# A change to a kernel

A Trainium2 kernel in Tile. Each change is traced through the code before it is run; then its result is given, and at the end why.

## The reference

~~~python
import numpy as np
import jax
import jax.numpy as jnp
def _softmax(x, axis=-1):
    return jax.nn.softmax(x, axis=axis)
def _gelu(x):
    return jax.nn.gelu(x, approximate=True)
def _silu(x):
    return jax.nn.silu(x)
def _sigmoid(x):
    return jax.nn.sigmoid(x)
def _layernorm(x, axis=-1, eps=1e-05):
    m = jnp.mean(x, axis=axis, keepdims=True)
    v = jnp.var(x, axis=axis, keepdims=True)
    return (x - m) / jnp.sqrt(v + eps)
def _scatter_add(tgt, idx, src, axis=0):
    return tgt.at[idx].add(src)
def _segment_sum(src, seg, n):
    return jax.ops.segment_sum(src, seg, n)
kernel_name = 'mk_gnn_resnorm_d1_gnn_r16_4ca5b6'
def setup_inputs(seed: int=0):
    np.random.seed(seed)
    _w = jnp.asarray
    def _rec_inputs():
        import jax
        import jax.numpy as jnp
        _gk = jax.random.key(seed)
        x = -0.0002221 + 1 * jax.random.normal(jax.random.fold_in(_gk, 1), (3125, 768), jnp.float32)
        _s = jax.random.randint(jax.random.fold_in(_gk, 2), (25000,), 0, 3125, jnp.int32)
        _d = jax.random.randint(jax.random.fold_in(_gk, 3), (25000,), 0, 3125, jnp.int32)
        _loop = jnp.arange(3125, dtype=jnp.int32)
        src = jnp.concatenate([_s, _d, _loop])
        dst = jnp.concatenate([_d, _s, _loop])
        _o = jnp.argsort(dst, stable=True)
        src = src[_o]
        dst = dst[_o]
        edge_type_3 = jax.random.randint(jax.random.fold_in(_gk, 12), (53125,), 0, 3, jnp.int32)
        return (x, src, dst, edge_type_3)
    x, src, dst, edge_type_3 = _rec_inputs()
    def _L0_gnn_setup():
        import jax, jax.numpy as jnp
        import numpy as np
        NEG_SLOPE = 0.2
        EPS = 1e-16
        N_NODES = 2048
        N_EDGES = 10000
        DIM = 768
        HEADS1 = 4
        OUT1 = DIM // HEADS1
        HEADS2 = 1
        OUT2 = DIM
        N_REL = 3
        def rgat_conv(x, W, q, k, b, src, dst, etype, heads, out_ch, n_nodes):
            xr = jnp.einsum('nd,rdf->rnf', x, W)
            oi = xr[etype, dst]
            oj = xr[etype, src]
            qi = oi @ q
            kj = oj @ k
            alpha = jax.nn.leaky_relu(qi + kj, NEG_SLOPE)
            m = jax.ops.segment_max(alpha, dst, num_segments=n_nodes)
            e = jnp.exp(alpha - m[dst])
            z = jax.ops.segment_sum(e, dst, num_segments=n_nodes)
            a = e / (z[dst] + EPS)
            msg = (a[:, :, None] * oj.reshape(-1, heads, out_ch)).reshape(-1, heads * out_ch)
            out = jax.ops.segment_sum(msg, dst, num_segments=n_nodes)
            return out + b
        key = jax.random.key(seed)
        ks = jax.random.split(key, 12)
        s = 0.02
        return {'x': jax.random.normal(ks[0], (N_NODES, DIM), dtype=jnp.float32), 'edge_index': jax.random.randint(ks[1], (2, N_EDGES), 0, N_NODES, dtype=jnp.int64), 'edge_type': jax.random.randint(ks[2], (N_EDGES,), 0, N_REL, dtype=jnp.int64), 'W1': jax.random.normal(ks[3], (N_REL, DIM, HEADS1 * OUT1), dtype=jnp.float32) * s, 'q1': jax.random.normal(ks[4], (HEADS1 * OUT1, HEADS1), dtype=jnp.float32) * s, 'k1': jax.random.normal(ks[5], (HEADS1 * OUT1, HEADS1), dtype=jnp.float32) * s, 'b1': jnp.zeros((HEADS1 * OUT1,), dtype=jnp.float32), 'W2': jax.random.normal(ks[6], (N_REL, DIM, HEADS2 * OUT2), dtype=jnp.float32) * s, 'q2': jax.random.normal(ks[7], (HEADS2 * OUT2, HEADS2), dtype=jnp.float32) * s, 'k2': jax.random.normal(ks[8], (HEADS2 * OUT2, HEADS2), dtype=jnp.float32) * s, 'b2': jnp.zeros((HEADS2 * OUT2,), dtype=jnp.float32)}
    _L0_gnn_all = _L0_gnn_setup()
    _L0_gnn_in = {k: v for k, v in _L0_gnn_all.items() if k in ('W1', 'q1', 'k1', 'b1', 'W2', 'q2', 'k2', 'b2')}
    del _L0_gnn_all
    return {'x': x, 'src': src, 'dst': dst, 'edge_type_3': edge_type_3, 'L0_gnn_W1': _L0_gnn_in['W1'], 'L0_gnn_q1': _L0_gnn_in['q1'], 'L0_gnn_k1': _L0_gnn_in['k1'], 'L0_gnn_b1': _L0_gnn_in['b1'], 'L0_gnn_W2': _L0_gnn_in['W2'], 'L0_gnn_q2': _L0_gnn_in['q2'], 'L0_gnn_k2': _L0_gnn_in['k2'], 'L0_gnn_b2': _L0_gnn_in['b2']}
def reference(x, src, dst, edge_type_3, L0_gnn_W1, L0_gnn_q1, L0_gnn_k1, L0_gnn_b1, L0_gnn_W2, L0_gnn_q2, L0_gnn_k2, L0_gnn_b2):
    import jax
    import jax.numpy as jnp
    def _L0_gnn_ref(x, edge_index, edge_type, W1, q1, k1, b1, W2, q2, k2, b2):
        import jax, jax.numpy as jnp
        import numpy as np
        NEG_SLOPE = 0.2
        EPS = 1e-16
        N_NODES = 2048
        N_EDGES = 10000
        DIM = 768
        HEADS1 = 4
        OUT1 = DIM // HEADS1
        HEADS2 = 1
        OUT2 = DIM
        N_REL = 3
        def rgat_conv(x, W, q, k, b, src, dst, etype, heads, out_ch, n_nodes):
            xr = jnp.einsum('nd,rdf->rnf', x, W)
            oi = xr[etype, dst]
            oj = xr[etype, src]
            qi = oi @ q
            kj = oj @ k
            alpha = jax.nn.leaky_relu(qi + kj, NEG_SLOPE)
            m = jax.ops.segment_max(alpha, dst, num_segments=n_nodes)
            e = jnp.exp(alpha - m[dst])
            z = jax.ops.segment_sum(e, dst, num_segments=n_nodes)
            a = e / (z[dst] + EPS)
            msg = (a[:, :, None] * oj.reshape(-1, heads, out_ch)).reshape(-1, heads * out_ch)
            out = jax.ops.segment_sum(msg, dst, num_segments=n_nodes)
            return out + b
        src, dst = (edge_index[0], edge_index[1])
        n = x.shape[0]
        h = rgat_conv(x, W1, q1, k1, b1, src, dst, edge_type, HEADS1, OUT1, n)
        h = jax.nn.elu(h)
        out = rgat_conv(h, W2, q2, k2, b2, src, dst, edge_type, HEADS2, OUT2, n)
        return out
    edge_index = jnp.stack([src, dst])
    x = _layernorm(x + _L0_gnn_ref(x, edge_index, edge_type_3, L0_gnn_W1, L0_gnn_q1, L0_gnn_k1, L0_gnn_b1, L0_gnn_W2, L0_gnn_q2, L0_gnn_k2, L0_gnn_b2), axis=-1)
    return x
_drawn_inputs = setup_inputs
def setup_inputs(seed=0):
    import zlib
    import numpy as np
    out = dict(_drawn_inputs(seed))
    spreads = {'L0_gnn_b1': (0.0, 0.1), 'L0_gnn_b2': (0.0, 0.1)}
    factors = {'L0_gnn_W1': 2.93, 'L0_gnn_q1': 8.0, 'L0_gnn_k1': 8.0, 'L0_gnn_q2': 8.0, 'L0_gnn_k2': 8.0}
    for name, (base, spread) in spreads.items():
        noise = np.random.default_rng([zlib.crc32(name.encode()), seed]).standard_normal(out[name].shape)
        drawn = base * np.exp(spread * noise) if base else spread * noise
        out[name] = jnp.asarray(drawn.astype(out[name].dtype))
    for name, factor in factors.items():
        out[name] = (out[name] * factor).astype(out[name].dtype)
    return out
~~~

## The kernel

This version passes the check below. Parts that the changes do not touch are left out, as marked.

~~~python
from contextlib import ExitStack
import concourse.bass as bass
import concourse.tile as tile
from concourse import mybir
from concourse._compat import with_exitstack
from concourse.masks import make_identity
F32 = mybir.dt.float32
F32R = mybir.dt.float32r
F16 = mybir.dt.float16
BF = mybir.dt.bfloat16
I32 = mybir.dt.int32
AF = mybir.ActivationFunctionType
# ... lines 13 to 17 left out
P = 128
# ... lines 19 to 21 left out
BIG = float(2**100)
# ... lines 23 to 28 left out
SLL = 9
# ... lines 30 to 43 left out
):
    nc = tc.nc
    N, D = x.shape
    R = layers[0]["W"].shape[0]
    E = src.shape[0]
    NB = (N + P - 1) // P
    NP = NB * P
    DT = D // P
    HALF = D // 2
    l1, l2 = layers
    H1 = l1["H"]
    F1 = D // H1
    EP = 125
    ET = E // EP
    assert EP * ET == E and D % P == 0 and H1 == 4 and l2["H"] == 1 and R == 3
    RW = D + 4
    HW = RW // 2
    CW = F1 + 1
    LL = FRONT + E + BACK
    NK = (NB - 1) * SL + SLL
    V, S, G, T = nc.vector, nc.scalar, nc.gpsimd, nc.tensor
    OOB = float(1 << 20)
    dram = ctx.enter_context(tc.tile_pool(name="fdram", bufs=1, space=DRAM))
    keep = ctx.enter_context(tc.tile_pool(name="keep", bufs=1))
# ... lines 68 to 70 left out
    tab1 = dram.tile([NP * R, RW], F32, name="ftab1")
    tab2 = dram.tile([NP * R, RW], F32, name="ftab2")
    kt1 = dram.tile([NP * R, 4], F32, name="kt1")
    xb_d = dram.tile([NP, D], F32, name="xb_d")
    w2_d = dram.tile([R * DT * P, 2 * D], F32, name="w2_d")
    ident = keep.tile([P, P], F32, name="fident")
    make_identity(nc, ident)
    row = keep.tile([P, P], F32, name="frow")
    G.iota(row, pattern=[[1, P]], base=0, channel_multiplier=0, allow_small_or_imprecise_dtypes=True)
    col = keep.tile([P, 1], F32, name="fcol")
    G.iota(col, pattern=[[0, 1]], base=0, channel_multiplier=1, allow_small_or_imprecise_dtypes=True)
    rel3 = keep.tile([P, R, 3], F32, name="rel3")
    for r in range(R):
        V.memset(rel3[:, r, :], float(r))
# ... lines 85 to 90 left out
    pall = keep.tile([P, NB, SL, H1], F32, name="pall")
    q1s = keep.tile([P, NB, H1, R, 3], BF, name="q1s")
    q2s = keep.tile([P, NB, R, 3], BF, name="q2s")
    wkq2 = keep.tile([P, R * DT, 2], F32, name="wkq2")
# ... lines 95 to 102 left out
    class Buffers:
        def __init__(self):
            w = [("W", i) for i in range(R * DT)]
# ... lines 106 to 108 left out
        def __getitem__(self, key):
            t = share[self.at[key]]
            return t if key[0] == "row" else t[:, :D]
        def want(self, *key):
            self.waiting.insert(0, key)
            self.go()
        def free(self, *key):
            self.spare.append(self.at.pop(key))
            self.go()
        def go(self):
            while self.waiting and self.spare:
                key = self.waiting.pop(0)
                self.at[key] = self.spare.pop(0)
# ... lines 122 to 129 left out
    def prepare(work, bank, wide, half):
        def tile_(dt):
            return work.tile([EP, ET], dt, name="e", bufs=6)
        di, si, ti = tile_(I32), tile_(I32), tile_(I32)
        for t, a in ((di, dst), (si, src), (ti, etype)):
            nc.scalar.dma_start(t, a.rearrange("(p t) -> p t", p=EP))
        cnt = work.tile([EP, 32], F32, name="cnt")
        V.memset(cnt, 0.0)
        pad = work.tile([P, 4, BACK // P], F32, name="pad")
        padb = work.tile([P, BACK // P], BF, name="padb")
        front = work.tile([P, 4, FRONT // P], F32, name="front")
        V.memset(pad[:, 0:3], 8192.0 * BIG)
        V.memset(pad[:, 3], -BIG)
        V.memset(front, -BIG)
# ... lines 144 to 149 stand in the diff
        dB = tile_(F32)
        V.tensor_scalar(dB, di, BIG, None, op0=ALU.mult)
        store(ed_d[1], dB)
        for a, lo_, n in ((front, 0, FRONT), (pad, FRONT + E, BACK)):
            G.dma_start(ed_d[:, lo_:lo_ + n].rearrange("r (p k) -> p r k", p=P), a)
            G.dma_start(dr_d[0, lo_:lo_ + n].rearrange("(p k) -> p k", p=P), padb[:, :n // P])
        blk = tile_(I32)
        V.tensor_single_scalar(blk, di, 7, op=ALU.logical_shift_right)
# ... lines 158 to 164 stand in the diff
                c = ed_d[1:2, FRONT:FRONT + 1]
                G.dma_start(win, bass.AP(tensor=c.tensor, offset=c.offset, ap=[[ET, EP], [1, ET + P]]))
                rx = tile_(F32)
                V.scalar_tensor_tensor(rx, si, float(R), ti, op0=ALU.mult, op1=ALU.add)
                store(ed_d[0], rx)
                yield
                tf = tile_(F32)
                V.tensor_copy(tf, ti)
                store(ed_d[2], tf)
                yield
                V.tensor_single_scalar(di, di, P - 1, op=ALU.bitwise_and)
# ... lines 176 to 178 left out
        junk = tile_(F32)
        V.tensor_tensor(junk, dB, win[:, 1:ET + 1], op=ALU.is_gt)
        V.tensor_reduce(cnt[:, 30:31], junk, AX.X, ALU.add)
        yield
        V.tensor_tensor(junk, dB, win[:, P:ET + P], op=ALU.is_equal)
        V.tensor_reduce(cnt[:, 31:32], junk, AX.X, ALU.add)
        yield
        df = tile_(F32)
        V.tensor_sub(df, dB, win[:, 1:ET + 1])
        store(ed_d[3], df)
        yield
        yield
# ... lines 191 to 197 stand in the diff
        V.tensor_sub(big[:, :NB], cf[:, 1:NB + 1], cf[:, 0:NB])
        V.tensor_scalar(big[:, :NB - 1], big[:, :NB - 1], float(CAP), None, op0=ALU.is_gt)
        V.tensor_scalar(big[:, NB - 1:NB], big[:, NB - 1:NB], float(SLL * P), None, op0=ALU.is_gt)
        V.tensor_copy(big[:, 30:32], cf[:, 30:32])
        V.memset(big[:, NB:30], 0.0)
        tot = work.tile([1, 1], F32, name="tot")
        V.tensor_reduce(tot, big, AX.X, ALU.add)
        V.tensor_copy(flag, tot)
        yield
    def transposes(psum, blocks):
        pts = []
        for i in range(DT // 2):
            pt = psum.tile([P, 2, 2 * P], F32, name=f"pt{i}", bufs=2)
            for f in range(2):
                for c, a in enumerate(blocks):
                    T.transpose(pt[:, f, c * P:(c + 1) * P], a[:, (2 * i + f) * P:(2 * i + f + 1) * P], ident)
            pts.append(pt)
        return pts
    def split_parts(work, pts, w, name="t"):
        parts = []
        for i, pt in enumerate(pts):
            H, L = (work.tile([P, 2, w if name != "t" else 2 * P], F32R, name=f"{name}{s}{i}",
                              bufs=2 if name == "t" else 1) for s in "HL")
            S.copy(H[:, :, :w], pt[:, :, :w])
# ... lines 222 to 224 left out
    def times(to, a, parts):
        w = to.shape[-1]
        n = 0
        for i, hl in enumerate(parts):
            for t in hl:
                for f in range(2):
                    T.matmul(to, a[:, 2 * i + f, :], t[:, f, :w], start=(n == 0), stop=(n == 2 * DT - 1))
                    n += 1
    def weights_kq(buf, work, psum, bank, wk, kqs, wH, wL, nodes, more):
        kqr = work.tile([P, DT, 2, H1], F32, name="kqr", bufs=1)
        for s, name in ((0, "k"), (1, "q")):
            nc.sync.dma_start(kqr[:, :, s, :], l1[name].rearrange("(t p) h -> p t h", p=P))
        V.memset(kqs.bitcast(F32), 0.0)
        kq = kqr.rearrange("p t s h -> p t (s h)")
        V.tensor_copy(kqs[:, :, 0:8], kq)
        V.tensor_sub(kqs[:, :, 8:16], kq, kqs[:, :, 0:8].bitcast(F32))
        V.memset(wk.bitcast(F32), 0.0)
        buf.go()
        more(1)
        def turn(m):
            raw = [buf["W", 2 * m + c] for c in range(2)]
            pts = transposes(psum, raw)
# ... lines 247 to 253 stand in the diff
            r, t = divmod(2 * m, DT)
            pk = bank[:, :2 * P]
            times(pk, kqs, parts)
            sm = work.tile([P, 2 * P], F32, name="sm", bufs=2)
            S.copy(sm[:16], pk[:16, :2 * P])
            return r, t, sm
        def place(r, t, sm):
# ... lines 261 to 270 stand in the diff
        got = {}
        prod = {}
        for m in range(M + 2):
            if m < M:
                got[m] = turn(m)
            nodes(m - M)
            if 0 <= m - 1 < M:
# ... lines 278 to 284 stand in the diff
            return (2 * m - 1, min(2, NB + 1 - 2 * m)) if m else (0, 1)
        def turn(m):
            b, nb = chunk(m)
            pts = transposes(psum, [buf["x", b + c] for c in range(nb)])
            for c in range(nb):
                buf.free("x", b + c)
            if m > 1:
                place(m - 2, prod.pop(m - 2))
            return split_parts(work, pts, nb * P, "t" if m else "t0")
        def product(m, parts):
# ... lines 295 to 298 left out
            S.copy(sm[:48, :w], pk[:48])
            return sm
        def place(m, sm):
            b, nb = chunk(m)
            pb = bank[:, 2 * P:]
            if m >= NCH - 2:
                pb = psum.tile([P, 2, 2 * P], F32, name="pt0", bufs=2)[:, 0, :]
            for c in range(nb):
                T.transpose(pb[:, c * 48:(c + 1) * 48], sm[:48, c * P:(c + 1) * P], ident[:48, :48])
            g = work.tile([P, 2, 48], F32, name="g48", bufs=2)
            S.copy(g[:, :nb], pb[:, :48 * nb].rearrange("p (c k) -> p c k", c=nb))
            kk = pre.tile([P, 2, R, H1], F32, name="kk", bufs=2)
            g4 = g.rearrange("p c (s r a h) -> p c s r a h", s=2, r=R, a=2)
            for c in range(nb):
                V.tensor_add(kk[:, c], g4[:, c, 0, :, 0, :], g4[:, c, 1, :, 0, :])
            (G if m < NCH - 4 else nc.sync).dma_start(
                kt1[b * P * R:(b + nb) * P * R, :].rearrange("(c p r) h -> p c r h", c=nb, r=R), kk[:, :nb])
# ... lines 316 to 369 stand in the diff
    def gather_rows(to, tab, b, j):
        i = ridx[:, b]
        if b in first_rows:
            i = rfirst[:, first_rows[b]]
        G.indirect_dma_start(out=to, out_offset=None, in_=tab, in_offset=_index(i[:, j:j + 1]),
                             bounds_check=NP * R - 1, oob_is_err=False)
    def start(b, into):
        if b not in into:
            into[b] = nc.sync.value_load(starts[0:1, b:b + 1], min_val=0, max_val=E)
        return into[b]
# ... lines 380 to 384 left out
    def a_load(pre, b):
        s = a_st[b] = {}
        r0 = start(b, regs)
        s["T"] = pre.tile([3 * SL, P], F32, name="T", bufs=2)
        nc.sync.dma_start(s["T"], at(ed_d, 0, 0, [[LL, 3], [P, SL], [1, P]], r0))
# ... lines 390 to 394 left out
    def x_load(pre, b):
        n = min(P, N - b * P)
        xs[b] = pre.tile([P, D], F32, name="xr", bufs=1)
        if n < P:
            V.memset(xs[b], 0.0)
        nc.sync.dma_start(xs[b][:n], x[b * P:b * P + n, :])
    def second_weights(r, wH, wL):
        i = slice(r * DT, (r + 1) * DT)
        w = w2_d[r * DT * P:(r + 1) * DT * P, :].rearrange("(i p) (s c f) -> p s i c f", p=P, s=2, c=2)
        for c in range(2):
            for s, o in ((0, wH), (1, wL)):
                nc.scalar.dma_start(o.bitcast(F32)[:, i, c * HW:c * HW + HALF], w[:, s, :, c])
                yield
        V.tensor_copy(wH[:, i, HALF:HW], wkq2[:, i])
        V.tensor_sub(wL[:, i, HALF:HW], wkq2[:, i], wH[:, i, HALF:HW].bitcast(F32))
    def phase1(pre, work, psum, wH, wL, qq):
        kts = [work.tile([P, SL, H1], F32, name=f"kt{i}", bufs=1) for i in range(3)]
        als = [work.tile([P, SL + 2, H1], F32, name=f"al{i}", bufs=1) for i in range(2)]
        for t in als:
            V.memset(t, 0.0)
        rows = share[:3]
        for t in rows:
            V.memset(t.rearrange("p (h f) -> p h f", h=H1)[:, :, F1:CW], 1.0)
        st = a_st
        def a_window(b):
            s = st[b]
            s["f"] = work.tile([H1 * SL, 3 * P + 1], F32, name="w", bufs=2)
            nc.sync.dma_start(s["f"], at(ed_d, 3, -P - 1, [[P, SL], [0, H1], [1, 3 * P + 1]], start(b, regs)))
        def a_index(b):
            s = st[b]
            pT = s["pi"] = psum.tile([P, 512], F32, name="pT", bufs=1)
            T.transpose(pT[:, :3 * SL], s["T"], ident[:3 * SL, :3 * SL])
        def a_index2(b):
            pT = st[b]["pi"]
            V.tensor_scalar(dl[:, b, :], pT[:, SL:2 * SL], 1.0 / BIG, -float(P * b), op0=ALU.mult, op1=ALU.add)
            inv = work.tile([P, SL], F32, name="inv", bufs=2)
            V.tensor_scalar(inv, dl[:, b, :], float(P), OOB, op0=ALU.is_ge, op1=ALU.mult)
# ... lines 432 to 444 left out
        def a_q2(b):
            s = st[b]
            pq = psum.tile([P, 2, 512], F32, name="pq", bufs=1)
            nq = H1 * R * 3
            hs = SL // 2
            for j in range(SL):
                T.matmul(pq[:, j // hs, (j % hs) * nq:(j % hs + 1) * nq], s["sT"][:, j * P:(j + 1) * P],
                         q1s[:, b].rearrange("p h r s -> p (h r s)"), start=True, stop=True)
            s["pq"] = pq
        def a_q3(b):
            s = st[b]
            pq = s["pq"]
            nq = H1 * R * 3
            hs = SL // 2
            tq = work.tile([P, SL, H1, R * 3], F32, name="tq", bufs=1)
            for c in range(2):
                V.tensor_tensor(tq[:, c * hs:(c + 1) * hs],
                                pq[:, c, :hs * nq].rearrange("p (j h k) -> p j h k", j=hs, h=H1),
                                s["oh"][:, c * hs:(c + 1) * hs, None, :].to_broadcast([P, hs, H1, R * 3]), op=ALU.mult)
            s["qe"] = work.tile([P, SL, H1], F32, name="qe", bufs=2)
            V.tensor_reduce(s["qe"], tq, AX.X, ALU.add)
        def a_alpha(b):
            s = st[b]
            a = work.tile([P, SL, H1], F32, name="a", bufs=2)
            V.tensor_add(a, s["qe"], kts[b % 3])
            s["al"] = als[b % 2]
            V.scalar_tensor_tensor(s["al"][:, 1:SL + 1, :], a, NEG_SLOPE, a, op0=ALU.mult, op1=ALU.max)
        def a_max(b):
            s = st[b]
            pa = psum.tile([P, 512], F32, name="pa", bufs=1)
            for c in range(3):
                T.transpose(pa[:H1 * SL, c * P:(c + 1) * P],
                            s["al"].rearrange("p j h -> p (j h)")[:, c * H1:(c + SL) * H1], ident)
            s["pa"] = pa
        def a_scan(b):
            s = st[b]
            pa, f = s["pa"], s["f"]
            F, B = (share[i][:H1 * SL, b % 2 * HW:b % 2 * HW + n] for i, n in ((7, 3 * P), (8, 2 * P)))
            V.tensor_tensor_scan(F, f[:, 0:3 * P], pa[:H1 * SL, :3 * P], -3e38, op0=ALU.add, op1=ALU.max)
            V.tensor_tensor_scan(B[:, ::-1], f[:, P + 1:3 * P + 1][:, ::-1], F[:, P:3 * P][:, ::-1], -3e38,
                                 op0=ALU.add, op1=ALU.max)
            s["e"] = work.tile([H1 * SL, P], F32, name="e", bufs=2)
            V.tensor_sub(s["e"], pa[:H1 * SL, P:2 * P], B[:, :P])
            S.activation(s["e"], s["e"], AF.Exp)
        def a_back(b):
            s = st[b]
            pT = s["pT"] = psum.tile([P, 512], F32, name="pT", bufs=1)
            T.transpose(pT[:, :H1 * SL], s["e"], ident[:H1 * SL, :H1 * SL])
        def a_put(b):
            pT = st.pop(b)["pT"]
            V.tensor_copy(pall[:, b].rearrange("p j h -> p (j h)"), pT[:, :H1 * SL])
        xt = {}
        b2r = share[5][:, :D]
        nc.sync.dma_start(b2r, l2["b"][None, :].to_broadcast([P, D]))
        spare = {NB - 2: dict(name="kq2", bufs=1), NB - 1: dict(name="w2hl", bufs=1)}
        def d_turn(b):
            xr = xs.pop(b)
            xt[b] = work.tile([P, 2, DT, P], F32R, **spare.get(b, dict(name="xT", bufs=2)))
            pt = psum.tile([P, 2, 512], F32, name="px", bufs=1)
            for t in range(DT):
                T.transpose(pt[:, t // 3, (t % 3) * P:(t % 3 + 1) * P], xr[:, t * P:(t + 1) * P], ident)
            p3 = pt[:, :, :3 * P]
            st["x", b] = xr, p3
        def d_split(b):
            xr, p3 = st.pop(("x", b))
            xT = xt[b].rearrange("p s (c t) n -> p s c (t n)", c=2)
            S.copy(xT[:, 0], p3)
            V.tensor_sub(xT[:, 1], p3, xT[:, 0].bitcast(F32))
            xb = share[4][:, :D]
            V.tensor_add(xb, xr, b2r)
            nc.sync.dma_start(xb_d[b * P:(b + 1) * P, :], xb)
        def d_group(b, r, c):
            po = psum.tile([P, 512], F32, name="po", bufs=2)
            xT = xt[b]
            n = 0
            for t in range(DT):
                i = r * DT + t
                sl = slice(c * HALF, (c + 1) * HALF)
                for s, w in ((0, wH), (0, wL), (1, wH)):
                    T.matmul(po[:, :HALF], xT[:, s, t, :], w[:, i, sl], start=(n == 0), stop=(n == 3 * DT - 1))
                    n += 1
            st["po", b, r, c] = po
        n_rows = []
        def d_row(b, r, c):
            po = st.pop(("po", b, r, c))
# ... lines 530 to 532 left out
            to = o.rearrange("p (h f) -> p h f", h=H1)[:, 2 * c:2 * c + 2, :F1]
            S.copy(to, po[:, :HALF].rearrange("p (h f) -> p h f", h=2))
            if c == 1:
                nc.sync.dma_start(
                    tab1[b * P * R:(b + 1) * P * R, :].rearrange("(p r) f -> p r f", r=R)[:, r, :], o)
        w2 = {}
        kq2 = work.tile([P, 2, D], F32, name="kq2", bufs=1)
        def w_load(i):
# ... lines 541 to 543 left out
            r, t = divmod(i, DT)
            w2[i] = share[3][:, :D]
            nc.sync.dma_start(w2[i], l2["W"][r, t * P:(t + 1) * P, :])
        def w_split(i):
            w = w2.pop(i)
            hl = work.tile([P, 2, D], F32R, name="w2hl", bufs=1)
            S.copy(hl[:, 0, :], w)
            V.tensor_sub(hl[:, 1, :], w, hl[:, 0, :].bitcast(F32))
            for s in range(2):
                j = work.tile([P, D], BF, name="w2j", bufs=1)
                V.scalar_tensor_tensor(j, w, 1.0, kq2[:, s, :], op0=ALU.mult, op1=ALU.mult,
                                       accum_out=wkq2[:, i, s:s + 1])
            nc.sync.dma_start(w2_d[i * P:(i + 1) * P, :].rearrange("p (s f) -> p s f", s=2), hl.bitcast(F32))
        def slots(b):
            return SLL if b == NB - 1 else SL
        a_index(0)
        a_index2(0)
        for j in range(SL):
# ... lines 562 to 570 stand in the diff
            for j in range(slots(b)):
                a_gather(b, j)
        def a_loads(b):
            a_load(pre, b)
        def a_loads2(b):
            a_load2(work, b)
# ... lines 577 to 583 stand in the diff
                 (2, a_window), (3, a_q3), (4, a_alpha), (5, a_max), (6, a_scan), (7, a_back), (8, a_put))
        last = ((-14, a_loads), (-9, a_loads2), (-9, a_index), (-8, a_index2), (-8, a_gathers), (-4, a_q), (-3, a_q2),
                (-3, a_window), (-2, a_q3), (-1, a_alpha), (0, a_max), (1, a_scan), (2, a_back), (3, a_put))
        for b in [*reversed(range(NB - 1)), NB - 1]:
            for d, f in steps if b < NB - 1 else last:
# ... lines 589 to 607 stand in the diff
                if m < 5:
                    x_load(pre, GB + 2 + m // 2)
            if m in (9, 17):
                w2s = second_weights(m // 16, wH, wL)
            if 9 <= m < 25:
                next(w2s, None)
            if 2 <= b < 2 + R * DT:
                if i == 0:
                    w_load(b - 2)
                if i == 2:
                    w_split(b - 2)
            if n < len(groups):
                d_group(*groups[n])
            if 0 < n <= len(groups):
                d_row(*groups[n - 1])
    def phase2(work, psum, wH, wL):
        bias1 = work.tile([P, D], F32, name="fbias1", bufs=1)
        nc.sync.dma_start(bias1, l1["b"][None, :].to_broadcast([P, D]))
        last_w2 = second_weights(R - 1, wH, wL)
        gs = share
# ... lines 628 to 636 left out
        def slot(k):
            if k < SLL:
                return NB - 1, k
            return divmod(k - SLL, SL)
        def gather(k):
            b, j = slot(k)
            gather_rows(gs[k % NG], tab1, b, j)
        def whole(k):
            return k < 8 and k % 2 == 1
        def high(k):
            b, j = slot(k)
            g = gs[k % NG]
            if whole(k):
                sel = work.tile([P, H1, P], F32, name="L", bufs=3)
                for h in range(H1):
                    V.tensor_scalar(sel[:, h], row, dl[:, b, j:j + 1], pall[:, b, j, h:h + 1],
                                    op0=ALU.is_equal, op1=ALU.mult)
# ... lines 654 to 656 left out
            for h in range(H1):
                c = slice(h * CW, (h + 1) * CW)
                S.activation(H[:, c], g[:, c], AF.Copy, scale=pall[:, b, j, h:h + 1])
            sel = work.tile([P, P], F32R, name="sel", bufs=4)
            (V if k % 3 == 0 else G).tensor_scalar(sel, row, dl[:, b, j:j + 1], None, op0=ALU.is_equal)
            st[k] = [sel, H]
        def low(k):
# ... lines 664 to 669 left out
            for h in range(H1):
                c = slice(h * CW, (h + 1) * CW)
                V.scalar_tensor_tensor(L[:, c], g[:, c], pall[:, b, j, h:h + 1], H[:, c].bitcast(F32),
                                       op0=ALU.mult, op1=ALU.subtract)
            st[k].append(L)
        def sums(k):
# ... lines 676 to 679 left out
            if whole(k):
                sel = st.pop(k)
                for h in range(H1):
                    c = slice(h % 2 * CW, (h % 2 + 1) * CW)
                    T.matmul(acc[:, h // 2, c], sel[:, h], gs[k % NG][:, h * CW:(h + 1) * CW], start=False,
                             stop=(k in ends2), skip_group_check=True)
                return
            sel, H, L = st.pop(k)
            for i, a in enumerate((H, L)):
                for c in range(2):
                    T.matmul(acc[:, c, :HW], sel, a[:, c * HW:(c + 1) * HW], start=(j == 0 and i == 0),
                             stop=(k in ends2 and i == 1), skip_group_check=True)
        def e_y(b):
# ... lines 693 to 695 left out
            V.tensor_scalar(rz, acc[:, :, :, F1], EPS, None, op0=ALU.add)
            V.reciprocal(rz, rz)
            y = s["y"] = work.tile([P, D], F32, name="y", bufs=1)
            for h in range(H1):
                f = slice(h * F1, (h + 1) * F1)
                V.scalar_tensor_tensor(y[:, f], acc[:, h // 2, h % 2, :F1], rz[:, h // 2, h % 2:h % 2 + 1],
                                       bias1[:, f], op0=ALU.mult, op1=ALU.add)
        def e_x(b):
            s = blk[b]
            s["ey"] = work.tile([P, D], F32, name="ey", bufs=1)
            S.activation(s["ey"], s["y"], AF.Exp)
# ... lines 707 to 710 left out
        def e_t(b):
            s = blk[b]
            pt = psum.tile([P, 2, 512], F32, name="pt", bufs=1)
            s["hT"] = work.tile([P, 2, DT, P], F32R, name="hT", bufs=2)
            for t in range(DT):
                T.transpose(pt[:, t // 3, (t % 3) * P:(t % 3 + 1) * P], s["ey"][:, t * P:(t + 1) * P], ident)
            s["pt"] = pt
        def e_s(b):
# ... lines 719 to 721 left out
            S.copy(hT[:, 0], p3)
# ... lines 723 to 727 left out
        def d_part(b, r, c, i):
            s = blk[b]
            if i == 0:
                s["po", r, c] = psum.tile([P, 512], F32, name="po", bufs=2)
            po, hT = s["po", r, c], s["hT"]
            wd = HW if c == 0 else HALF
            sl = slice(c * HW, c * HW + wd)
            for t in (2 * i, 2 * i + 1):
                for n, (k, w) in enumerate(((0, wH), (0, wL), (1, wH))):
                    T.matmul(po[:, :wd], hT[:, k, t, :], w[:, r * DT + t, sl], start=(t == 0 and n == 0),
                             stop=(t == DT - 1 and n == 2))
        def d_row(b, r, c):
            s = blk[b]
            wd = HW if c == 0 else HALF
            po = s["po", r, c]
            o = s["o"] = rows[(b * R + r) % 3] if c == 0 else s["o"]
            S.copy(o[:, c * HW:c * HW + wd], po[:, :wd])
            if c == 0:
                if r == 0:
                    s["q"] = work.tile([P, R], F32, name="q2", bufs=2)
                V.tensor_copy(s["q"][:, r:r + 1], po[:, HALF + 1:HW])
# ... lines 749 to 753 left out
        ev = {}
        def when(k, f, *a):
            ev.setdefault(k, []).append((f, a))
        LAG = 8
        first = SLL + LAG - 1
        for d, f in ((0, e_h), (1, e_t), (1, e_s), (1, e_s2)):
            when(first + d, f, order[0])
        for i, b in enumerate(order):
# ... lines 762 to 766 left out
            for m in range(SL):
                rc = divmod(m // 3, 2)
                k = e + m if i else first + 2 + m * (SL + 5) // SL
# ... lines 770 to 773 left out
        for k in range(max(ev) + 1):
# ... lines 775 to 780 left out
            if k == first:
# ... lines 782 to 787 left out
            for f, a in ev.get(k, []):
# ... lines 789 to 792 left out
    def x_load3(b):
        nc.sync.dma_start(xbs[b % len(xbs)], xb_d[b * P:(b + 1) * P, :])
    def phase3(work, psum):
# ... lines 796 to 800 left out
        gs = [work.tile([P, PART, RW], F32, name=f"G{i}", bufs=1) for i in range(NT)]
# ... lines 802 to 809 left out
        V.tensor_copy(rowp, row)
        def gather(k):
            b, j = divmod(k, SL)
# ... lines 813 to 820 left out
        def a_spread(b, i):
# ... lines 822 to 826 left out
            T.matmul(bc[:, :n], one, s["d"][:, 4 * i * P:4 * i * P + n], start=True, stop=True)
# ... lines 828 to 838 left out
        def a_q2(b):
# ... lines 840 to 842 left out
            for j in range(SL):
                T.matmul(pq[:, j * nq:(j + 1) * nq], s["sT"][:, j * P:(j + 1) * P],
# ... lines 845 to 851 left out
        def a_alpha(b):
            s = blk[b]
            a = work.tile([P, SL], F32, name="a", bufs=2)
            for i in range(PS):
                k = b * PS + i
                V.tensor_add(a[:, i * PART:(i + 1) * PART], s["qe"][:, i * PART:(i + 1) * PART], gs[k % NT][:, :, HALF])
            al = als[b % 2]
            V.scalar_tensor_tensor(al[:, 1:SL + 1], a, NEG_SLOPE, a, op0=ALU.mult, op1=ALU.max)
        def a_turn(b):
            pa = blk[b]["pa"] = psum.tile([P, 512], F32, name="pa", bufs=1)
            for c in range(3):
                T.transpose(pa[:SL, c * P:(c + 1) * P], als[b % 2][:, c:c + SL], ident)
# ... lines 864 to 873 left out
        def a_exp(b):
            e = blk[b]["e"]
            S.activation(e, e, AF.Exp)
        def a_back(b):
            s = blk[b]
            T.transpose(s["pa"][:, 3 * P:3 * P + SL], s["e"], ident[:SL, :SL])
# ... lines 880 to 887 left out
        def high(k):
            b, j = divmod(k, SL)
            g = gs[k // PART % NT][:, k % PART, :]
            p = blk[b]["p"][:, j:j + 1]
            if whole(k):
                sel = work.tile([P, P], F32, name="selp", bufs=4)
                V.tensor_scalar(sel, rowp, dl[:, b, j:j + 1], p, op0=ALU.is_equal, op1=ALU.mult)
# ... lines 895 to 897 left out
            S.activation(H, g, AF.Copy, scale=p)
            sel = work.tile([P, P], F32R, name="sel", bufs=4)
            if late(k):
                G.tensor_scalar(sel, row, dl[:, b, j:j + 1], None, op0=ALU.is_equal)
# ... lines 902 to 904 left out
        def low(k):
            if whole(k):
                return
            b, j = divmod(k, SL)
            g = gs[k // PART % NT][:, k % PART, :]
            L = work.tile([P, RW], F32R, name="L", bufs=3)
            V.scalar_tensor_tensor(L, g, blk[b]["p"][:, j:j + 1], st[k][1].bitcast(F32), op0=ALU.mult, op1=ALU.subtract)
            st[k].append(L)
        def sums(k):
            b, j = divmod(k, SL)
            sel, *parts = st.pop(k)
# ... lines 916 to 918 left out
            for i, a in enumerate(parts):
                for c in range(2):
                    T.matmul(acc[:, c, :HW], sel, a[:, c * HW:(c + 1) * HW], start=(j == 0 and i == 0),
                             stop=(k in ends and i == len(parts) - 1))
        def e_y(b):
# ... lines 924 to 930 left out
            V.scalar_tensor_tensor(yc, acc[:, :, :HALF], rz, yc, op0=ALU.mult, op1=ALU.add)
        def e_n(b):
# ... lines 933 to 935 left out
            for c in range(2):
                V.bn_stats(stats[:, c, :], y[:, c * HALF:(c + 1) * HALF])
# ... lines 938 to 941 left out
        def e_sd(b):
            sd = blk[b]["sd"]
            S.activation(sd, sd, AF.Sqrt)
        def e_low(b):
# ... lines 946 to 949 left out
            V.scalar_tensor_tensor(s["low"], s["mv"][:, 0:1], -1.0, sd, op0=ALU.mult, op1=ALU.mult)
        def e_out(b):
# ... lines 952 to 954 left out
            S.activation(y, y, AF.Identity, bias=s["low"], scale=s["sd"])
            nc.sync.dma_start(out[b * P:b * P + n, :], y[:n])
        ev = {}
        def when(k, f, *a):
            ev.setdefault(k, []).append((f, a))
        LAG = SL + 11
# ... lines 961 to 974 left out
        for k in range(max(ev) + 1):
# ... lines 976 to 979 left out
            for f, a in ev.get(k, []):
# ... lines 981 to 985 left out
    with tc.manual_schedule():
        with tc.tile_pool(name="share", bufs=1) as pool:
            share = [pool.tile([P, RW], F32, name=f"share{i}") for i in range(9)]
            two = pall.rearrange("p b j h -> p (b j h)")
            xbs = [t[:, :D] for t in share] + [two[:, i * D:(i + 1) * D] for i in range(2)]
            with tc.tile_pool(name="wbuf", bufs=1) as wbuf:
                wH = wbuf.tile([P, R * DT, D + 2], F32R, name="wH")
                wL = wbuf.tile([P, R * DT, D + 2], F32R, name="wL")
                with tc.tile_pool(name="pre", bufs=1) as pre:
                    qq = pre.tile([P, NB, H1, R], F32, name="qq")
                    with tc.tile_pool(name="work0", bufs=1) as work, tc.tile_pool(
                        name="psum0", bufs=1, space=PSUM
                    ) as psum:
                        bank = psum.tile([P, 512], F32, name="bank")
                        bits = prepare(work, bank, share[8], share[6].bitcast(BF))
                        def more(n):
                            for _ in range(n):
                                next(bits, None)
                        buf = Buffers()
                        more(1)
                        wk, kqs = (work.tile([P, DT, P], F32R, name=n) for n in ("wk", "kqs"))
                        def edges_ready():
                            more(100)
                            for b in range(2):
                                a_load(pre, b)
                        turns = nodes_kq(buf, pre, work, psum, bank, wk, kqs, wH, wL, qq, more, edges_ready)
                        weights_kq(buf, work, psum, bank, wk, kqs, wH, wL, next(turns), more)
                        next(turns)
                    with tc.tile_pool(name="work1", bufs=1) as work, tc.tile_pool(
                        name="psum1", bufs=1, space=PSUM
                    ) as psum:
                        phase1(pre, work, psum, wH, wL, qq)
                with tc.tile_pool(name="work2", bufs=1) as work, tc.tile_pool(name="psum2", bufs=1, space=PSUM) as psum:
                    phase2(work, psum, wH, wL)
            with tc.tile_pool(name="work3", bufs=1) as work, tc.tile_pool(name="psum3", bufs=1, space=PSUM) as psum:
# ... lines 1021 to 1032 left out
):
    nc = tc.nc
    N, D = x.shape
    R = layers[0]["W"].shape[0]
    E = src.shape[0]
    NB = (N + P - 1) // P
    NP = NB * P
    DT = D // P
    HALF = D // 2
    EP = 125
    ET = E // EP
    assert EP * ET == E and D % P == 0
    NS = (E + NB * P) // P + 1
# ... lines 1046 to 1048 left out
    dram = ctx.enter_context(tc.tile_pool(name="dram", bufs=1, space=DRAM))
    const = ctx.enter_context(tc.tile_pool(name="const", bufs=1))
# ... lines 1051 to 1055 left out
    row = const.tile([P, P], F32, name="row")
    nc.gpsimd.iota(row, pattern=[[1, P]], base=0, channel_multiplier=0,
# ... lines 1058 to 1063 left out
    first = const.tile([P, NS], F32, name="first")
# ... lines 1065 to 1067 left out
    def load_weights(ly):
        H = ly["H"]
        w = wpool.tile([P, DT, R, 2, HALF + 4], F32, name="w")
        kq = wpool.tile([P, DT, 2, H], F32, name="kq")
        for s, name in ((0, "k"), (1, "q")):
            nc.sync.dma_start(kq[:, :, s, :], ly[name].rearrange("(t p) h -> p t h", p=P))
        for r in range(R):
            for t in range(DT):
                nc.sync.dma_start(
                    w[:, t, r, :, 0:HALF],
# ... lines 1078 to 1080 left out
    def attention_weights(ly, w, kq, work, psum):
        H = ly["H"]
        for r in range(R):
            for t in range(DT):
                wT = work.tile([P, DT, P], F32, name="wT")
                for g in range(2):
# ... lines 1087 to 1089 left out
                    nc.scalar.copy(wT[:, 3 * g:3 * g + 3, :].rearrange("p a b -> p (a b)"), pt[:, :3 * P])
                pk = psum.tile([P, 512], F32, name="po", bufs=4)
                for f in range(DT):
                    nc.tensor.matmul(pk[:, :2 * H], wT[:, f, :], kq[:, f].rearrange("p s h -> p (s h)"),
                                     start=(f == 0), stop=(f == DT - 1))
                nc.scalar.copy(w[:, t, r, :, HALF:HALF + H], pk[:, :2 * H].rearrange("p (s h) -> p s h", s=2))
    def table_rows(ly, work):
        H = ly["H"]
        F = D // H
        rows = [work.tile([P, D + 2 * H], F32, name=f"row{i}", bufs=1) for i in range(3)]
# ... lines 1100 to 1102 left out
    def dense(ly, block, w, rows, tab, qtab, work, psum, before=None):
        H = ly["H"]
        F = D // H
        CW = HALF + H
        RW = D + 2 * H
# ... lines 1108 to 1110 left out
        for b in range(NB):
# ... lines 1112 to 1114 left out
            xb = ahead.pop(0)
            xT = work.tile([P, DT, P], F32, name="xT", bufs=2)
            for g in range(2):
# ... lines 1118 to 1120 left out
                nc.scalar.copy(xT[:, 3 * g:3 * g + 3, :].rearrange("p a b -> p (a b)"), pt[:, :3 * P])
            qt = work.tile([P, R, 4], F32, name="qt", bufs=2)
            for r in range(R):
                o = rows[n_rows % 3]
                n_rows += 1
                for c in range(2):
                    po = psum.tile([P, 512], F32, name="po", bufs=4)
                    for t in range(DT):
                        nc.tensor.matmul(po[:, :CW], xT[:, t, :], w[:, t, r, c, :CW],
                                         start=(t == 0), stop=(t == DT - 1))
                    if H == 1:
                        to, feats = o[:, c * HALF:(c + 1) * HALF], po[:, :HALF]
                    else:
                        to = o[:, c * HC * (F + 1):(c + 1) * HC * (F + 1)].rearrange(
                            "p (h f) -> p h f", h=HC)[:, :, :F]
                        feats = po[:, :HALF].rearrange("p (h f) -> p h f", h=HC)
                    nc.scalar.copy(to, feats)
                    if c == 0:
                        nc.scalar.copy(o[:, RW - H:RW], po[:, HALF:CW])
                    else:
                        got = po[:, HALF:CW]
                        nc.scalar.copy(qt[:, r, :], got if H == 4 else got.to_broadcast([P, 4]))
                nc.sync.dma_start(tab[r * NP + b * P:r * NP + (b + 1) * P, :], o)
            nc.sync.dma_start(qtab.rearrange("(r n) h -> n r h", r=R)[b * P:(b + 1) * P], qt)
    def count_edges(prep):
        srci = prep.tile([EP, ET], I32, name="srci")
        dsti = prep.tile([EP, ET], I32, name="dsti")
        eti = prep.tile([EP, ET], I32, name="eti")
        for t, a in ((dsti, dst), (srci, src), (eti, etype)):
            nc.scalar.dma_start(t, a.rearrange("(p t) -> p t", p=EP))
# ... lines 1151 to 1155 left out
        blk = prep.tile([EP, ET], I32, name="blk")
        nc.vector.tensor_single_scalar(blk, dsti, 7, op=ALU.logical_shift_right)
        erec = prep.tile([EP, ET, 4], I32, name="erec")
        nc.vector.memset(erec[:, :, 3:4], 0)
        nc.vector.scalar_tensor_tensor(erec[:, :, 0], eti, float(NP), srci, op0=ALU.mult, op1=ALU.add)
        nc.vector.scalar_tensor_tensor(erec[:, :, 1], eti, float(NP), dsti, op0=ALU.mult, op1=ALU.add)
        nc.vector.scalar_tensor_tensor(erec[:, :, 2], blk, -float(P), dsti, op0=ALU.mult, op1=ALU.add)
        oh = prep.tile([EP, NB, ET], BF, name="oh")
        nc.vector.tensor_tensor(oh, blk[:, None, :].to_broadcast([EP, NB, ET]),
                                row[:EP, :NB, None].to_broadcast([EP, NB, ET]), op=ALU.is_equal)
        s = prep.tile([EP, NB, ET], F32, name="s")
# ... lines 1167 to 1170 left out
        for g in range(1, GG):
            nc.vector.tensor_add(s4[:, :, g, :], s4[:, :, g, :],
                                 s4[:, :, g - 1, GJ - 1:GJ].to_broadcast([EP, NB, GJ]))
        cnt = prep.tile([EP, NB], F16, name="cnt")
        nc.vector.tensor_copy(cnt, s[:, :, ET - 1])
        below = prep.tile([EP, EP], F16, name="below")
# ... lines 1177 to 1180 left out
    def place_edges(prep, psum, erec, oh, s, cnt, below, ones):
        pc = psum.tile([P, 2, 64], F32, name="pc", bufs=1)
# ... lines 1183 to 1207 left out
        nc.vector.scalar_tensor_tensor(to, lo, float(NS), hi, op0=ALU.mult, op1=ALU.add)
# ... lines 1209 to 1232 left out
        nc.vector.scalar_tensor_tensor(last, sb, float(P), last, op0=ALU.mult, op1=ALU.add)
# ... lines 1234 to 1251 left out
    def edges(ly, tab, qtab, agg, work, psum):
        H = ly["H"]
        F = D // H
        RW = D + 2 * H
# ... lines 1256 to 1320 left out
        def sums(k):
            s = st[k]
            po = psum.tile([P, 2, 512], F32, name="po", bufs=2)
# ... lines 1324 to 1379 left out
        b = work.tile([P, D], F32, name="bias", bufs=1)
# ... lines 1381 to 1383 left out
    def tables(n, ly):
        RW = D + 2 * ly["H"]
# ... lines 1386 to 1388 left out
    tab1, qtab1, agg1 = tables(1, l1)
    tab2, qtab2, agg2 = tables(2, l2)
    w1, kq1 = load_weights(l1)
    with tc.tile_pool(name="prep", bufs=1) as prep, tc.tile_pool(name="dwork", bufs=2) as work, tc.tile_pool(
# ... lines 1393 to 1409 left out
    with tc.tile_pool(name="ework", bufs=2) as work, tc.tile_pool(name="epsum", bufs=2, space=PSUM) as psum:
        w2, kq2 = load_weights(l2)
        edges(l1, tab1, qtab1, agg1, work, psum)
    with tc.tile_pool(name="dwork2", bufs=2) as work, tc.tile_pool(name="dpsum2", bufs=2, space=PSUM) as psum:
# ... lines 1414 to 1430 left out
    with tc.tile_pool(name="ework2", bufs=2) as work, tc.tile_pool(name="epsum2", bufs=2, space=PSUM) as psum:
        edges(l2, tab2, qtab2, agg2, work, psum)
    with tc.tile_pool(name="fwork", bufs=3) as work:
# ... lines 1434 to 1485 left out
~~~

## The check

Each version is built for the chip and then run in the instruction-level simulator with its race detector on. The run must end, and the outputs must be finite and agree with the reference within bounds. A version can fail by a data race, a semaphore race, a deadlock, NaN or inf, wrong values, a read of memory that it has not written, or a refusal by the build. The simulator fills memory that was never written with NaN and refuses most reads of bytes that still belong to an earlier tile. Tile gives a tile its slot at its first write; tiles of one tag take their slots in the order in which the code first writes them, while other ready work may be reordered; a deadlock over slots is found when the kernel is built.

## Change 1, to the kernel above

~~~diff
--- before.py
+++ after.py
@@ -144,6 +144,8 @@
         V.memset(padb, 0.0)
         ones = work.tile([EP, 1], F32, name="ones")
         V.memset(ones, 1.0)
+        half_b = work.tile([EP, 32], F32, name="half_b")
+        V.tensor_scalar(half_b, row[:EP, :32], -0.5, None, op0=ALU.add)
         yield
         def store(to, t):
             G.dma_start(to[FRONT:FRONT + E].rearrange("(p t) -> p t", p=EP), t)
@@ -158,7 +160,7 @@
         bb, junk, dr = (half[:EP, i * ET:(i + 1) * ET] for i in range(3))
         V.tensor_copy(bb, blk)
         for b in range(NB + 1):
-            V.tensor_scalar(junk, bb, float(b), 0.0, op0=ALU.is_lt, op1=ALU.add, accum_out=cnt[:, b:b + 1])
+            S.activation(junk, bb, AF.Sign, bias=half_b[:, b:b + 1], scale=-1.0, accum_out=cnt[:, b:b + 1])
             yield
             if b == 10:
                 win = wide[:EP, :ET + P]
@@ -191,7 +193,8 @@
         pc = bank[:, :2 * P]
         T.matmul(pc[:1, :32], ones, cnt, start=True, stop=True)
         cf = work.tile([1, 32], F32, name="cf")
-        V.tensor_copy(cf, pc[:1, :32])
+        V.tensor_copy(cf[:, 30:32], pc[:1, 30:32])
+        V.tensor_scalar(cf[:, :30], pc[:1, :30], 0.5, 0.5 * E, op0=ALU.mult, op1=ALU.add)
         V.tensor_copy(starts, cf)
         yield
         big = work.tile([1, 32], F32, name="big")
@@ -247,7 +250,7 @@
             for c in range(2):
                 i = 2 * m + c
                 S.copy(wH[:, i, :D], raw[c])
-                (V if i % 3 == 2 else G).tensor_sub(wL[:, i, :D], raw[c], wH[:, i, :D].bitcast(F32))
+                G.tensor_sub(wL[:, i, :D], raw[c], wH[:, i, :D].bitcast(F32))
                 buf.free("W", i)
             return split_parts(work, pts, 2 * P)
         def product(m, parts):
@@ -261,10 +264,10 @@
             pb = bank[:, 2 * P:]
             for c in range(2):
                 T.transpose(pb[:, c * 16:(c + 1) * 16], sm[:16, c * P:(c + 1) * P], ident[:16, :16])
-            g = work.tile([P, 2, 16], F32, name="g16", bufs=2)
-            V.tensor_copy(g, pb[:, :32].rearrange("p (c k) -> p c k", c=2))
+            g = pb[:, :32].rearrange("p (c k) -> p c k", c=2)
             w = work.tile([P, 2, 8], F32, name="w8", bufs=2)
-            V.tensor_add(w, g[:, :, 0:8], g[:, :, 8:16])
+            V.tensor_copy(w, g[:, :, 0:8])
+            V.tensor_add(w, w, g[:, :, 8:16])
             V.tensor_copy(wk[:, t:t + 2, r * 8:r * 8 + 8], w)
             V.tensor_sub(wk[:, t:t + 2, 24 + r * 8:32 + r * 8], w, wk[:, t:t + 2, r * 8:r * 8 + 8].bitcast(F32))
         M = R * DT // 2
@@ -278,7 +281,6 @@
                 prod[m - 1] = product(m - 1, got.pop(m - 1))
             if 0 <= m - 2 < M:
                 place(*prod.pop(m - 2))
-            more(1)
     def nodes_kq(buf, pre, work, psum, bank, wk, kqs, wH, wL, qq, more, edges_ready):
         NCH = NB // 2 + 1
         def chunk(m):
@@ -316,54 +318,23 @@
             for c in range(nb):
                 (G if m < NCH - 4 else V).tensor_add(qq[:, b + c].rearrange("p h r -> p r h"), g4[:, c, 0, :, 1, :],
                                                      g4[:, c, 1, :, 1, :])
-        def first(i):
-            g, i = divmod(i, 3)
-            r, c = divmod(g, 2)
-            if i == 0 and c == 0:
-                buf.want("row", r)
-            if i == 0:
-                po[g] = psum.tile([P, 512], F32, name="po", bufs=1)
-            tH, tL = got[0][i]
-            for t in (2 * i, 2 * i + 1):
-                for n, (a, w) in enumerate(((tH, wH), (tH, wL), (tL, wH))):
-                    T.matmul(po[g][:, :HALF], a[:, t % 2, :], w[:, r * DT + t, c * HALF:(c + 1) * HALF],
-                             start=(t == 0 and n == 0), stop=(t == DT - 1 and n == 2))
-            if i < 2:
-                return
-            o = buf["row", r]
-            if c == 0:
-                G.memset(o.rearrange("p (h f) -> p h f", h=H1)[:, :, F1:CW], 1.0)
-            S.copy(o.rearrange("p (h f) -> p h f", h=H1)[:, 2 * c:2 * c + 2, :F1],
-                   po.pop(g)[:, :HALF].rearrange("p (h f) -> p h f", h=2))
-            if c == 1:
-                nc.scalar.dma_start(tab1[:P * R, :].rearrange("(p r) f -> p r f", r=R)[:, r, :], o)
-                buf.free("row", r)
         got = {}
         prod = {}
-        po = {}
-        left = iter(range(6 * R))
-        def fill(n):
-            for _, i in zip(range(n), left):
-                first(i)
         def begin(m):
             if m in (-5, 0):
                 got[len(got)] = turn(len(got))
-            fill(early.get(m, 0))
-        early = {-4: 1, -3: 1, -2: 1, -1: 1, 0: 2, 1: 1}
         yield begin
-        fills = [0] + [1] * 12 + [2, 0]
         for m in range(1, NCH + 2):
             if m >= NCH:
                 place(m - 2, prod.pop(m - 2))
             elif m > 1:
                 got[m] = turn(m)
-            fill(fills[m])
             if 0 <= m - 1 < NCH:
                 prod[m - 1] = product(m - 1, got[m - 1])
             more(3)
             if m == NCH - 3:
                 edges_ready()
-                x_load(pre, 1)
+                x_load(pre, 0)
         yield
     ends = {min((b + 1) * SL, NK) - 1 for b in range(NB)}
     regs = {}
@@ -562,9 +533,9 @@
             a_gather(0, j)
         for b in range(2):
             a_load2(work, b)
-        d_turn(1)
-        d_split(1)
-        x_load(pre, 2)
+        d_turn(0)
+        d_split(0)
+        x_load(pre, 1)
         to = [q1s.rearrange("p b h r s -> p b (h r) s")[:, :, :, i] for i in range(3)]
         split3(to, qq.rearrange("p b h r -> p b (h r)"), work, [P, NB, H1 * R])
         def a_gathers(b):
@@ -577,7 +548,7 @@
         def x_next(b):
             x_load(pre, b)
         GB = NB - 4
-        groups = [(b, r, c) for b in range(1, GB) for r in range(R) for c in range(2)]
+        groups = [(b, r, c) for b in range(GB) for r in range(R) for c in range(2)]
         groups += [(b, r, c) for r in range(R) for b in range(GB, NB) for c in range(2)]
         ev = {}
         steps = ((-9, a_loads), (-9, a_loads2), (-6, a_index), (-5, a_index2), (-5, a_gathers), (1, a_q), (2, a_q2),
@@ -589,19 +560,14 @@
                 d += 2 * (d >= 4 and b < 8)
                 if 6 * b + d >= 0:
                     ev.setdefault(6 * b + d, []).append((f, b))
-        for b in range(2, GB + 1):
-            for d, f, o in ((-8, d_turn, 0), (-7, d_split, 0), (-7, x_next, 1)):
+        for b in range(1, GB + 1):
+            for d, f, o in ((-2, d_turn, 0), (-1, d_split, 0), (-1, x_next, 1)):
                 ev.setdefault(6 * b + d, []).append((f, b + o))
         for n in range(max(ev) + 1):
             for f, b in ev.get(n, ()):
                 f(b)
             b, i = divmod(n, 6)
-            if n == 2:
-                nc.sync.dma_start(share[3][:, :D], x[:P, :])
-            if n == 8:
-                V.tensor_add(share[4][:, :D], share[3][:, :D], b2r)
-                nc.sync.dma_start(xb_d[:P, :], share[4][:, :D])
-            m = n - 6 * (GB - 1)
+            m = n - 6 * GB
             if m in (1, 3, 5):
                 d_turn(GB + 1 + m // 2)
                 d_split(GB + 1 + m // 2)
~~~

### Trace

1. The hunks, in order.
 - `prepare` gains `half_b` [125, 32] F32 in `work`, computed from `row`.
 - The edge count moves from a V `is_lt` to `S.activation(..., AF.Sign, ...)` with `accum_out=cnt[:, b:b+1]`.
 - `cf` is filled by two V ops that read `bank` (PSUM).
 - `wL` subtractions all go to G.
 - The `g16` tile goes; `g` becomes a PSUM view of `bank[:, 2P:]`, and `w8` is filled by a copy, then an add.
 - `more(1)` leaves the weights loop.
 - `first`, `fill`, `early` and the psum0 `po` tile go; `x_load(pre, 1)` becomes 0.
 - `phase1` starts with block 0, `groups` begins at b=0, the `d_turn` offsets become -2/-1/-1, the block 0 `xb_d` special case goes, and `m = n - 6 * GB`.

2. Count arithmetic. `half_b[:, b]` = b - 0.5. The activation gives Sign(-blk + b - 0.5): +1 for blk < b, otherwise -1, and never 0. With ET = 53125/125 = 425, a partition sums to 2c - 425, and the ones matmul gives 2C - 53125. Times 0.5 plus 26562.5, that is C exactly; C = 0 gives 0 and C = 53125 gives 53125. The Trainium skill's ScalarE page gives func(scale*in + bias) with a per-partition bias and an fp32 accumulator output, so the operands are legal. `half_b` is written by V from `row`, which iota wrote for all 128 partitions.

3. Do the unused columns hurt? NB = (3125+127)//128 = 25, so b = 0..25 are counted and columns 26..29 of `cnt` stay 0. They become 26562.5 in `cf`. `big` takes cf[0..25] and 30:32, and `V.memset(big[:, NB:30], 0.0)` covers 25..29. `start(b)` is called for blocks up to 24. Columns 30 and 31 are copied unscaled. Harmless.

4. `place` of the weights: `V.tensor_copy(w, g[:, :, 0:8])`, then `V.tensor_add(w, w, g[:, :, 8:16])`. Each has one PSUM input, within VectorE's limit. The next `times` into `bank[:, :2P]` shares the bank with these reads; both are accesses of the one tile `bank`, and same-bank pairs within a tensor are ordered. G on `wL` touches only SBUF.

5. Does `prepare` still finish without `more(1)`? For m = 1..10 the node loop calls `more(3)`, and at m = NCH-3 = 10 `edges_ready` calls `more(100)`, before its `a_load`. The `pc` matmul and the reads of `cf` stand in one segment with no yield between. Closed.

6. Parts slots without `first`. Tag "t" has two: W turn 8, then x turn 1 at begin(0). `product(8)` is issued in that same trip and releases W8. At m=2 turn 2 takes that slot and `product(1)` follows; m=3 reuses the slot of 1. `got[0]` is in "t0" and is read by `product(0)` at m=1. No slot cycle. Buffers loses only the "row" requests, so x tiles arrive no later; its initial list is left out.

7. Block pipeline in phase 1. `x_load(pre, 0)` fills `xs[0]`, `d_turn(0)`/`d_split(0)` consume it, then `x_load(pre, 1)`. For b=1, turn is at n=4, split and the load of 2 at n=5, first group at n=6. For b=21: 124, 125 (load of 22), 126. The shifted m gives turns of 22, 23, 24 at n=127, 129, 131; their first groups are 128, 130, 132. xT has two slots: 22 takes that of 20, whose last group is n=125. `d_split(0)` writes `xb_d` for block 0, so the removed special case is covered. `rows` columns of ones are memset at the top of `phase1`.

8. Second-layer weights. m=9 is n=135, after the r=0 groups 126..133. m=17 is n=143, after the r=1 groups 134..141. The generator yields four times, so the V copies for r=1 fall on the fifth `next`, n=147. That needs n=147 to exist, which raises the question of how far the loop runs.

9. Loop end. `for n in range(max(ev) + 1)`. Block 23 uses `steps`; its largest key is `a_put` at 6*23+8 = 146 (the +2 is only for b < 8). Block 24 uses `last`; its largest is 6*24+3 = 147. The x pipeline reaches 6*21-1 = 125. So max(ev) = 147 and n runs 0..147.

10. Group count. GB = 21. Formerly 20*6 + 24 = 144 groups: the last `d_group` at n=143 and `d_row` at n=144 fitted. Now `for b in range(GB)` gives 21*6 = 126, plus 3*4*2 = 24, total 150. The last `d_row` needs n=150. The r=2 entries are 142, 143 for block 21; 144, 145 for 22; 146, 147 for 23; 148, 149 for 24.

11. Last trip, n=147: `d_group(*groups[147])` issues block 23's second half, and `d_row(*groups[146])` copies its first half. The `tab1` store stands under `if c == 1:`, so nothing is stored. Groups 148 and 149 are not issued at all. `def phase2` follows the loop directly, with no tail. The relation 2 rows of blocks 23 and 24, rows 3n+2 for n = 2944..3199, are therefore never written. The removed `first` covered block 0 only.

12. Who reads them? Phase 2's `gather_rows(gs[k % NG], tab1, b, j)` takes row 3*src + type. Sources 2944..3124 are 181 real nodes with about 17 edges each, a third of type 2: around a thousand edges. Every real node also has a self loop. The bounds check NP*R-1 admits these rows. `tab1` is a fresh DRAM tile holding NaN there. The rows go into H, L or `gs` and then the `acc` matmuls; a selector zero does not remove a NaN, since 0*NaN is NaN, so whole block sums are spoiled.

13. Forecast. The counting rewrite and the PSUM view should hold. The certain fault on every schedule is the loop ending three trips early, leaving `tab1` rows unwritten. Since the DMA can read that DRAM and its fill is NaN, the first visible failure should be NaN in the gathered rows and the output; a report as an unwritten read is the nearest alternative.

Verdict before the run: it produces NaN or inf (chance of passing: 3 in 100).

### Result

The version produced NaN or inf.

~~~text
NonfiniteError: ftab1_62 has 4632 nan elements, 4.6875% of the runs that the gather moves
~~~

## Trying a fix

Steps 9 to 11 found it: the loop ends at n=147, while 150 groups need n=150. The 4632 NaN elements in ftab1_62 are six whole rows of RW=772, and 6/128 is 4.6875%. The loop bound must cover the groups as well as the events.

~~~diff
--- before.py
+++ after.py
@@ -564,5 +564,5 @@
             for d, f, o in ((-2, d_turn, 0), (-1, d_split, 0), (-1, x_next, 1)):
                 ev.setdefault(6 * b + d, []).append((f, b + o))
-        for n in range(max(ev) + 1):
+        for n in range(max(max(ev), len(groups)) + 1):
             for f, b in ev.get(n, ()):
                 f(b)
~~~

The loop now reaches n=150, so groups 148 and 149 are issued and rows 146 to 149 are copied, with all three missing stores made. In the added trips m is 22 to 24: `next(w2s, None)` is exhausted safely, and no event or block load falls there. The relation 2 weights are replaced only in phase 2. Remaining risk is a value or slot fault that the NaN stop hid, likely small. Chance of passing: 88 in 100.

The patched version passed the check.

The pass confirms that covering the group count closes the fault; the patched version was not run on a chip. The patch cures it, adds no ordering and gives up no part of the change. The forecast's "all three missing stores made" is false: only groups 147 and 149 store, under `if c == 1:`, so two stores were missing. The added trips copy groups 147 to 149; 146 was already copied at n=147.

## Why change 1 failed

The rule that decides the case comes from the code: a loop that takes `groups[n]` and, one trip later, `groups[n - 1]` must run to n = `len(groups)`, whatever its largest event key. Before the change the block 0 groups were issued by `first`, which left 144, and the 148 trips covered them. A chip would be harmed too: by the code, those rows would hold whatever the DRAM held and would enter the sums (not run).

The trace in hindsight. Steps 9 to 11 decided it and hold. One side remark is false: step 5 puts the `pc` matmul and the reads of `cf` in one segment, but a `yield` stands after `V.tensor_copy(starts, cf)`, and the `big` reads of `cf` come after it. Only the reads of `pc` and that copy share the matmul's segment. This is harmless, because `cf` is its own tile in `work`. The check stopped at the gather, before the spoiled sums that step 12 goes on to describe; step 13 put NaN in the gathered rows first, as the message does.

The patched version keeps the Sign count and the PSUM view of steps 2 to 4, the slot order of step 6 and the block schedule of step 7, so those doubts are settled for the simulator only. Step 6 left the initial buffer list open because its lines are left out. The passing run showed no second fault.

To carry over. When work is moved into a list that a loop consumes by trip number, recount the list and the trip that drains its last entry, including the one-trip lag of the store, against a bound computed from something else, here `max(ev)`.
